# A change to a kernel

A Trainium2 kernel in Tile. Each change is traced through the code before it is run; then its result is given, and at the end why.

## The reference

~~~python
import numpy as np
import jax
import jax.numpy as jnp
def _softmax(x, axis=-1):
    return jax.nn.softmax(x, axis=axis)
def _gelu(x):
    return jax.nn.gelu(x, approximate=True)
def _silu(x):
    return jax.nn.silu(x)
def _sigmoid(x):
    return jax.nn.sigmoid(x)
def _layernorm(x, axis=-1, eps=1e-05):
    m = jnp.mean(x, axis=axis, keepdims=True)
    v = jnp.var(x, axis=axis, keepdims=True)
    return (x - m) / jnp.sqrt(v + eps)
def _scatter_add(tgt, idx, src, axis=0):
    return tgt.at[idx].add(src)
def _segment_sum(src, seg, n):
    return jax.ops.segment_sum(src, seg, n)
kernel_name = 'mk_flamingo_gated_d1_seqx_r4_0f3247'
def setup_inputs(seed: int=0):
    np.random.seed(seed)
    _w = jnp.asarray
    def _rec_inputs():
        import jax
        import jax.numpy as jnp
        _rk = jax.random.key(seed)
        x = -0.0003929 + 0.9999 * jax.random.normal(jax.random.fold_in(_rk, 1), (16, 112, 256), jnp.float32)
        _lenS = 112 - jax.random.randint(jax.random.fold_in(_rk, 7), (16,), 0, max(1, 112 // 4) + 1, jnp.int32)
        _lenS2 = 375 - jax.random.randint(jax.random.fold_in(_rk, 8), (16,), 0, max(1, 375 // 4) + 1, jnp.int32)
        _ctx_768P = jax.random.normal(jax.random.fold_in(_rk, 11), (16, 16, 192), jnp.float32)
        _ctx_768c = jax.random.dirichlet(jax.random.fold_in(_rk, 511), 0.3 * jnp.ones((16,), jnp.float32), (16, 375))
        _ctx_768t = jnp.einsum('bsk,bkd->bsd', _ctx_768c, _ctx_768P)
        _ctx_768t = _ctx_768t * jax.lax.rsqrt(jnp.mean(jnp.square(_ctx_768t)) + 1e-12) * 0.953939
        ctx_768 = 0.00095986 + 0.999812 * (_ctx_768t + 0.3 * jax.random.normal(jax.random.fold_in(_rk, 611), (16, 375, 192), jnp.float32))
        _validS = jnp.arange(112)[None, :] < _lenS[:, None]
        _validS2 = jnp.arange(375)[None, :] < _lenS2[:, None]
        _causal = jnp.tril(jnp.ones((112, 112), dtype=bool))
        mask_BxS2_bf1 = jnp.ones((16, 375), dtype=bool)
        _g = jax.random.normal(jax.random.fold_in(_rk, 9001), (2, 1), jnp.float32)
        _g = jnp.sign(_g) * jnp.maximum(jnp.abs(_g), 1.0) + (_g == 0) * 1.0
        g_xattn = _g[0]
        g_ffn = _g[1]
        return (x, ctx_768, mask_BxS2_bf1, g_xattn, g_ffn)
    x, ctx_768, mask_BxS2_bf1, g_xattn, g_ffn = _rec_inputs()
    def _L0_xattn_setup():
        import jax, jax.numpy as jnp
        import numpy as np
        DIM = 256
        CTX_DIM = 192
        HEADS = 16
        key = jax.random.key(seed)
        ks = jax.random.split(key, 7)
        B, N, M = (4, 1024, 64)
        x = jax.random.normal(ks[0], (B, N, DIM), dtype=jnp.float32)
        context = jax.random.normal(ks[1], (B, M, CTX_DIM), dtype=jnp.float32)
        context_mask = jnp.ones((B, M), dtype=bool)
        s_d = 1.0 / np.sqrt(DIM)
        s_c = 1.0 / np.sqrt(CTX_DIM)
        Wq = jax.random.normal(ks[2], (DIM, DIM), dtype=jnp.float32) * s_d
        Wk = jax.random.normal(ks[3], (CTX_DIM, DIM), dtype=jnp.float32) * s_c
        Wv = jax.random.normal(ks[4], (CTX_DIM, DIM), dtype=jnp.float32) * s_c
        Wo = jax.random.normal(ks[5], (DIM, DIM), dtype=jnp.float32) * s_d
        return {'x': x, 'context': context, 'context_mask': context_mask, 'Wq': Wq, 'Wk': Wk, 'Wv': Wv, 'Wo': Wo}
    _L0_xattn_all = _L0_xattn_setup()
    _L0_xattn_in = {k: v for k, v in _L0_xattn_all.items() if k in ('Wq', 'Wk', 'Wv', 'Wo')}
    del _L0_xattn_all
    def _L0_ffn_setup():
        import jax, jax.numpy as jnp
        import numpy as np
        D_MODEL, D_FF, N_EXPERTS, TOP_K = (256, 512, 8, 2)
        B, S = (2, 512)
        key = jax.random.key(seed)
        ks = jax.random.split(key, 6)
        sd = 1.0 / np.sqrt(D_MODEL)
        sf = 1.0 / np.sqrt(D_FF)
        return {'x': jax.random.normal(ks[0], (B, S, D_MODEL), jnp.float32), 'router_w': jax.random.normal(ks[1], (N_EXPERTS, D_MODEL), jnp.float32) * sd, 'gate_w': jax.random.normal(ks[2], (N_EXPERTS, D_MODEL, D_FF), jnp.float32) * sd, 'gate_b': jnp.zeros((N_EXPERTS, D_FF), jnp.float32), 'up_w': jax.random.normal(ks[3], (N_EXPERTS, D_MODEL, D_FF), jnp.float32) * sd, 'up_b': jnp.zeros((N_EXPERTS, D_FF), jnp.float32), 'down_w': jax.random.normal(ks[4], (N_EXPERTS, D_FF, D_MODEL), jnp.float32) * sf, 'down_b': jnp.zeros((N_EXPERTS, D_MODEL), jnp.float32)}
    _L0_ffn_all = _L0_ffn_setup()
    _L0_ffn_in = {k: v for k, v in _L0_ffn_all.items() if k in ('router_w', 'gate_w', 'gate_b', 'up_w', 'up_b', 'down_w', 'down_b')}
    del _L0_ffn_all
    return {'x': x, 'ctx_768': ctx_768, 'mask_BxS2_bf1': mask_BxS2_bf1, 'g_xattn': g_xattn, 'g_ffn': g_ffn, 'L0_xattn_Wq': _L0_xattn_in['Wq'], 'L0_xattn_Wk': _L0_xattn_in['Wk'], 'L0_xattn_Wv': _L0_xattn_in['Wv'], 'L0_xattn_Wo': _L0_xattn_in['Wo'], 'L0_ffn_router_w': _L0_ffn_in['router_w'], 'L0_ffn_gate_w': _L0_ffn_in['gate_w'], 'L0_ffn_gate_b': _L0_ffn_in['gate_b'], 'L0_ffn_up_w': _L0_ffn_in['up_w'], 'L0_ffn_up_b': _L0_ffn_in['up_b'], 'L0_ffn_down_w': _L0_ffn_in['down_w'], 'L0_ffn_down_b': _L0_ffn_in['down_b']}
def reference(x, ctx_768, mask_BxS2_bf1, g_xattn, g_ffn, L0_xattn_Wq, L0_xattn_Wk, L0_xattn_Wv, L0_xattn_Wo, L0_ffn_router_w, L0_ffn_gate_w, L0_ffn_gate_b, L0_ffn_up_w, L0_ffn_up_b, L0_ffn_down_w, L0_ffn_down_b):
    import jax
    import jax.numpy as jnp
    def _L0_xattn_ref(x, context, context_mask, Wq, Wk, Wv, Wo):
        import jax, jax.numpy as jnp
        import numpy as np
        DIM = 256
        CTX_DIM = 192
        HEADS = 16
        B, N, _ = x.shape
        M = context.shape[1]
        hd = DIM // HEADS
        scale = hd ** (-0.5)
        q = (x @ Wq).reshape(B, N, HEADS, hd).transpose(0, 2, 1, 3)
        k = (context @ Wk).reshape(B, M, HEADS, hd).transpose(0, 2, 1, 3)
        v = (context @ Wv).reshape(B, M, HEADS, hd).transpose(0, 2, 1, 3)
        scores = jnp.einsum('bhid,bhjd->bhij', q, k) * scale
        max_neg = -jnp.finfo(scores.dtype).max
        scores = jnp.where(context_mask[:, None, None, :], scores, max_neg)
        attn = jax.nn.softmax(scores, axis=-1)
        out = jnp.einsum('bhij,bhjd->bhid', attn, v)
        out = out.transpose(0, 2, 1, 3).reshape(B, N, DIM)
        return out @ Wo
    def _L0_ffn_ref(x, router_w, gate_w, gate_b, up_w, up_b, down_w, down_b):
        import jax, jax.numpy as jnp
        import numpy as np
        D_MODEL, D_FF, N_EXPERTS, TOP_K = (256, 512, 8, 2)
        B, S = (2, 512)
        b, s, d = x.shape
        xf = x.reshape(b * s, d)
        n = xf.shape[0]
        router_logits = xf @ router_w.T
        probs = jax.nn.softmax(router_logits, axis=-1)
        topv, topi = jax.lax.top_k(probs, TOP_K)
        mask = jnp.zeros_like(probs).at[jnp.arange(n)[:, None], topi].set(1.0)
        probs = probs * mask
        probs = probs / (probs.sum(axis=-1, keepdims=True) + 1e-09)
        g = jnp.einsum('nd,edf->nef', xf, gate_w) + gate_b
        u = jnp.einsum('nd,edf->nef', xf, up_w) + up_b
        h = jax.nn.silu(g) * u
        expert_out = jnp.einsum('nef,efd->ned', h, down_w) + down_b
        y = jnp.einsum('ne,ned->nd', probs, expert_out)
        return y.reshape(b, s, d)
    x = x + jnp.tanh(g_xattn[0]) * _L0_xattn_ref(_layernorm(x, axis=-1), ctx_768, mask_BxS2_bf1, L0_xattn_Wq, L0_xattn_Wk, L0_xattn_Wv, L0_xattn_Wo)
    x = x + jnp.tanh(g_ffn[0]) * _L0_ffn_ref(_layernorm(x, axis=-1), L0_ffn_router_w, L0_ffn_gate_w, L0_ffn_gate_b, L0_ffn_up_w, L0_ffn_up_b, L0_ffn_down_w, L0_ffn_down_b)
    return x
_drawn_inputs = setup_inputs
def setup_inputs(seed=0):
    import zlib
    import numpy as np
    out = dict(_drawn_inputs(seed))
    spreads = {'L0_ffn_gate_b': (0.0, 0.1), 'L0_ffn_up_b': (0.0, 0.1), 'L0_ffn_down_b': (0.0, 0.1)}
    factors = {}
    for name, (base, spread) in spreads.items():
        noise = np.random.default_rng([zlib.crc32(name.encode()), seed]).standard_normal(out[name].shape)
        drawn = base * np.exp(spread * noise) if base else spread * noise
        out[name] = jnp.asarray(drawn.astype(out[name].dtype))
    for name, factor in factors.items():
        out[name] = (out[name] * factor).astype(out[name].dtype)
    return out
~~~

## The kernel

This version passes the check below. Parts that the changes do not touch are left out, as marked.

~~~python
from contextlib import ExitStack
import concourse.bass as bass
import concourse.tile as tile
from concourse import mybir
# ... lines 5 to 10 stand in the diff
PSUM = bass.MemoryType.PSUM
def merge(*lists):
    order = [
        ((i + 0.5) / len(steps), n, i) for n, steps in enumerate(lists) for i in range(len(steps))
    ]
    for _, n, i in sorted(order):
        lists[n][i]()
@with_exitstack
def kernel_body(
    ctx: ExitStack,
    tc: tile.TileContext,
    x: bass.AP,
    ctxT: bass.AP,
    mask: bass.AP,
    g_xattn: bass.AP,
    g_ffn: bass.AP,
    wq: bass.AP,
# ... lines 28 to 31 left out
    gate_w: bass.AP,
    gate_bT: bass.AP,
    up_w: bass.AP,
    up_bT: bass.AP,
    down_w: bass.AP,
    down_b: bass.AP,
    out: bass.AP,
):
    nc = tc.nc
    B, N, D = x.shape
    C, M = ctxT.shape[1], ctxT.shape[2]
    H, HD = 16, 16
    E, _, F = gate_w.shape
    KD = D // 128
    C1 = C - 128
    NG = H // 4
    R_MAX, R_MASK = HD, HD + 1
# ... lines 49 to 54 stand in the diff
    EPS = 1e-5
    BIG = 1e30
# ... lines 57 to 80 stand in the diff
    nc.gpsimd.memset(mhalf, -0.5)
    gates = const.tile([128, 2], F32)
    nc.sync.dma_start(out=gates[:, 0:1], in_=g_xattn.partition_broadcast(128))
    nc.sync.dma_start(out=gates[:, 1:2], in_=g_ffn.partition_broadcast(128))
    tg = const.tile([128, 2], F32)
# ... lines 86 to 101 stand in the diff
        mv = small.tile([N, nc.vector.BN_AGGR_DIM], F32, name="mv", tag="mv")
        nc.vector.bn_aggr(mv, stats)
        ve = small.tile([N, 1], F32, name="ve", tag="ve")
        nc.vector.tensor_scalar_add(ve, mv[:, 1:2], EPS)
        rstd = small.tile([N, 1], F32, name="rstd", tag="rstd")
        nc.gpsimd.tensor_tensor(rstd, ve, mhalf[:N], ALU.pow)
# ... lines 108 to 132 stand in the diff
        load_ctx(0)
        wv0 = ac.tile([128, D], F32)
        nc.sync.dma_start(out=wv0, in_=wv[0:128])
        wv1 = ac.tile([C1 + 1, D], F32)
        nc.gpsimd.memset(wv1[C1 : C1 + 1], 0.0)
        nc.sync.dma_start(out=wv1[0:C1], in_=wv[128:C])
        wop = ac.tile([128, NG, D], F32)
        nc.gpsimd.memset(wop, 0.0)
        for r in range(4):
            nc.sync.dma_start(
# ... lines 143 to 152 stand in the diff
            wqp[:, :, 0:HD], stage_q.rearrange("p k (h d) -> p (k h) d", d=HD)
        )
        wk0 = ac.tile([128, H, 32], F32)
        nc.gpsimd.memset(wk0, 0.0)
        nc.gpsimd.tensor_copy(
            wk0[:, :, 0:HD], stage_k[:, 0, :].rearrange("p (h d) -> p h d", d=HD)
        )
        wk1 = ac.tile([C1 + 1, H, 32], F32)
        nc.gpsimd.memset(wk1, 0.0)
        nc.gpsimd.tensor_copy(
            wk1[:C1, :, 0:HD], stage_k[:C1, 1, :].rearrange("p (h d) -> p h d", d=HD)
        )
        nc.gpsimd.memset(wk1[C1 : C1 + 1, :, R_MASK : R_MASK + 1], 1.0)
        id4 = ident.rearrange("p (r d) -> p r d", d=32)
        row_max = ac.tile([128, 1], F32)
        nc.vector.reduce_sum(row_max, id4[:, :, R_MAX], axis=AX.X)
        row_mask = ac.tile([128, 1], F32)
        nc.vector.reduce_sum(row_mask, id4[:, :, R_MASK], axis=AX.X)
        spread = ac.tile([128, 4, 32], F32)
        nc.vector.tensor_copy(
            spread, id4[:, :, R_MAX : R_MAX + 1].to_broadcast([128, 4, 32])
        )
        valid = ac.tile([B, 1], F32)
        nc.vector.reduce_max(valid, mu, axis=AX.X)
        valid_b = ac.tile([B, 128], F32)
        nc.vector.tensor_copy(valid_b, valid.to_broadcast([B, 128]))
        vps = ps_m.tile([128, 512], F32, name="vps", tag="m")
        nc.tensor.transpose(vps[:, :B], valid_b, ident[:B, :B])
        q_scale = ac.tile([128, B], F32)
# ... lines 182 to 193 stand in the diff
                xns[b] = a2.tile([N, D], F32, name=f"xn_{b}", tag="xn")
                layernorm(xs[b // GB][:, b % GB, :], xns[b])
            return run
        def before(b):
            s = st[b] = {}
            steps = []
            vt, mt = v_sb[b % 2], m_sb[b % 2]
# ... lines 201 to 206 stand in the diff
                    nc.tensor.transpose(
                        ps[:, k * N : (k + 1) * N],
                        xns[b][:, k * 128 : (k + 1) * 128],
                        ident[:N, :N],
                    )
                s["xnT"] = a2.tile([128, KD, N], F32, name=f"xnT_{b}", tag="xnT")
                nc.scalar.copy(s["xnT"].rearrange("p k n -> p (k n)"), ps[:, : KD * N])
            def qproj():
                ps = ps_m.tile([128, 512], F32, name=f"q_{b}", tag="m")
                for g in range(NG):
                    for k in range(KD):
                        nc.tensor.matmul(
                            ps[:, g * N : (g + 1) * N],
# ... lines 220 to 222 left out
                            stop=(k == KD - 1),
# ... lines 224 to 233 left out
            def kproj(g):
                def run():
                    c0, c1 = ctx_tiles[b]
                    if g == 0:
                        s["k"] = a2.tile([128, NG, M], F32, name=f"k_{b}", tag="k")
                    ps = ps_m.tile([128, 512], F32, name=f"kp_{b}_{g}", tag="m")
# ... lines 240 to 249 left out
            def vproj(c):
                def run():
                    c0, c1 = ctx_tiles[b]
                    ps = ps_m.tile([128, 512], F32, name=f"vp_{b}_{c}", tag="m")
# ... lines 254 to 265 left out
            def row_maxima(g, r):
                def run():
                    ps = ps_s.tile([128, 512], F32, name=f"s_{b}_{g}_{r}", tag="s")
                    rows = slice(32 * r, 32 * r + 32)
# ... lines 270 to 280 left out
            def q_less_max():
                ps = ps_m.tile([128, 512], F32, name=f"mt_{b}", tag="m")
# ... lines 283 to 290 left out
            steps += [load, xt, qproj]
            for g in range(NG):
                steps.append(kproj(g))
                if g < NKC:
                    steps.append(vproj(g))
                steps += [row_maxima(g, r) for r in range(4)]
                if g == 1 and b + 1 < B:
                    steps.append(norm(b + 1))
            steps.append(q_less_max)
            return steps
        def after(b):
            s = st[b]
            steps = []
            vt = v_sb[b % 2]
            pts = {}
            def scores(rp, c):
# ... lines 307 to 317 stand in the diff
                            rows = slice(32 * r, 32 * r + 32)
                            nc.tensor.matmul(
                                pss[r][:KC, g * N : (g + 1) * N],
                                lhsT=s["k"][rows, g, c * KC : (c + 1) * KC],
                                rhs=s["q2"][rows, g * N : (g + 1) * N],
                                start=True,
# ... lines 324 to 351 stand in the diff
            s = st[b]
            blk, bi = b // GB, b % GB
            xb = xs[blk][:, bi, :]
            def normalise():
                dps = ps_m.tile([128, 512], F32, name=f"d_{b}", tag="m")
                nc.tensor.matmul(
                    dps[:, : NG * N],
                    lhsT=spread.rearrange("p r d -> p (r d)"),
                    rhs=s["osb"],
# ... lines 361 to 369 stand in the diff
                for g in range(NG):
                    nc.tensor.matmul(
                        ps[:N, :D],
                        lhsT=s["on"][:, g * N : (g + 1) * N],
                        rhs=wop[:, g, :],
                        start=(g == 0),
                        stop=(g == NG - 1),
                    )
                nc.vector.scalar_tensor_tensor(
# ... lines 379 to 410 stand in the diff
                nc.vector.reduce_max(mx, lg, axis=AX.X)
                ex = small.tile([N, GB, E], F32, name="ex", tag="ex")
                nc.vector.tensor_tensor(ex, lg, wide(mx), ALU.subtract)
                nc.scalar.activation(ex, ex, AF.Exp)
                sm = small.tile([N, GB], F32, name="sm", tag="sm")
                nc.vector.reduce_sum(sm, ex, axis=AX.X)
                nc.vector.reciprocal(sm, sm)
                pr = small.tile([N, GB, E], F32, name="pr", tag="pr")
                nc.vector.tensor_tensor(pr, ex, wide(sm), ALU.mult)
                full = [N, GB, E, E]
                others = pr.unsqueeze(2).to_broadcast(full)
                own = pr.unsqueeze(3).to_broadcast(full)
                eq = small.tile(full, F32, name="eq", tag="eq", bufs=2)
                nc.vector.tensor_tensor(eq, others, own, ALU.is_equal)
                nc.vector.tensor_tensor(
                    eq, eq, tri.unsqueeze(1).to_broadcast(full), ALU.mult
                )
                gt = small.tile(full, F32, name="gt", tag="gt", bufs=2)
                nc.vector.tensor_tensor(gt, others, own, ALU.is_gt)
                nc.vector.tensor_tensor(gt, gt, eq, ALU.add)
                rank = small.tile([N, GB, E], F32, name="rank", tag="rank")
                nc.vector.reduce_sum(rank, gt, axis=AX.X)
                top = small.tile([N, GB, E], F32, name="top", tag="top")
                nc.vector.scalar_tensor_tensor(top, rank, 1.5, pr, ALU.is_lt, ALU.mult)
                tot = small.tile([N, GB], F32, name="tot", tag="tot")
# ... lines 436 to 453 stand in the diff
                    nc.tensor.matmul(
                        pb[:N, :D],
                        lhsT=pT[:, i * N : (i + 1) * N],
                        rhs=db,
# ... lines 458 to 464 stand in the diff
            return steps
        norm(0)()
        for b in range(-1, B + 1):
            merge(
                before(b + 1) if b + 1 < B else [],
# ... lines 470 to 539 stand in the diff
    from concourse.bass_utils import run_bass_kernel_spmd
    def bias_rows(a):
        e, f = a.shape
        return a.reshape(e * f // 128, 128).T
    a = {k: np.asarray(v) for k, v in inputs.items()}
    given = {
        "x": a["x"],
        "ctxT": a["ctx_768"].transpose(0, 2, 1),
        "mask": a["mask_BxS2_bf1"].view(np.uint8),
# ... lines 549 to 554 left out
        "routerT": a["L0_ffn_router_w"].T,
# ... lines 556 to 564 left out
    for name, v in given.items():
        v = np.ascontiguousarray(v)
        arrays[f"in_{name}_dram"] = v
        args.append(
            nc.dram_tensor(
# ... lines 570 to 572 left out
    args.append(nc.dram_tensor("out_dram", a["x"].shape, F32, kind="ExternalOutput").ap())
# ... lines 574 to 577 left out
~~~

## The check

Each version is built for the chip and then run in the instruction-level simulator with its race detector on. The run must end, and the outputs must be finite and agree with the reference within bounds. A version can fail by a data race, a semaphore race, a deadlock, NaN or inf, wrong values, a read of memory that it has not written, or a refusal by the build. The simulator fills memory that was never written with NaN and refuses most reads of bytes that still belong to an earlier tile. Tile gives a tile its slot at its first write; tiles of one tag take their slots in the order in which the code first writes them, while other ready work may be reordered; a deadlock over slots is found when the kernel is built.

## Change 1, to the kernel above

~~~diff
--- before.py
+++ after.py
@@ -5,6 +5,7 @@
 from concourse.masks import make_identity
 from concourse._compat import with_exitstack
 F32 = mybir.dt.float32
+I32 = mybir.dt.int32
 AF = mybir.ActivationFunctionType
 ALU = mybir.AluOpType
 AX = mybir.AxisListType
@@ -49,6 +50,13 @@
     KC = 125
     NKC = M // KC
     NF = F // 128
+    T = B * N
+    TOP = 2
+    BLK = 128
+    CAP = T
+    NBLK = TOP * T // BLK + E - 1
+    BMAX = CAP // BLK
+    W = D + 2
     GB = 4
     NB = B // GB
     TB = GB * N
@@ -57,24 +65,25 @@
     const = ctx.enter_context(tc.tile_pool(name="const", bufs=1))
     xp = ctx.enter_context(tc.tile_pool(name="xp", bufs=1))
     small = ctx.enter_context(tc.tile_pool(name="small", bufs=4))
-    wpool = ctx.enter_context(tc.tile_pool(name="w", bufs=3))
-    xs = [xp.tile([N, GB, D], F32, name=f"xs{i}", tag=f"xs{i}") for i in range(NB)]
-    xn2T = [xp.tile([128, KD, TB], F32, name=f"xn2T{i}", tag=f"xn2T{i}") for i in range(NB)]
-    probs = [xp.tile([N, GB, E], F32, name=f"probs{i}", tag=f"probs{i}") for i in range(NB)]
-    acc = [xp.tile([N, GB, D], F32, name=f"acc{i}", tag=f"acc{i}") for i in range(NB)]
+    wpool = ctx.enter_context(tc.tile_pool(name="w", bufs=1))
+    dram = ctx.enter_context(tc.tile_pool(name="dram", bufs=1, space=bass.MemoryType.DRAM))
+    xs = {}
     def load_x(i):
+        xs[i] = xp.tile([N, GB, D], F32, name=f"xs{i}", tag="xs", bufs=2)
         nc.sync.dma_start(
             out=xs[i], in_=x[i * GB : (i + 1) * GB].rearrange("b p d -> p b d")
         )
+    routed = dram.tile([E * CAP, W], F32, name="routed", tag="routed")
+    total = dram.tile([T + BLK, D], F32, name="total", tag="total")
+    bias_d = dram.tile([E, 2, F], F32, name="bias_d", tag="bias_d")
     load_x(0)
+    wg = wpool.tile([128, E, KD, F], F32, name="wg", tag="wg")
+    wu = wpool.tile([128, E, KD, F], F32, name="wu", tag="wu")
+    wd = wpool.tile([128, E, NF, D], F32, name="wd", tag="wd")
     def load_w(e):
-        wg = wpool.tile([128, KD, F], F32, name=f"wg{e}", tag="wg")
-        nc.sync.dma_start(out=wg, in_=gate_w[e].rearrange("(k p) f -> p k f", p=128))
-        wu = wpool.tile([128, KD, F], F32, name=f"wu{e}", tag="wu")
-        nc.sync.dma_start(out=wu, in_=up_w[e].rearrange("(k p) f -> p k f", p=128))
-        wd = wpool.tile([128, NF, D], F32, name=f"wd{e}", tag="wd")
-        nc.sync.dma_start(out=wd, in_=down_w[e].rearrange("(k p) d -> p k d", p=128))
-        return wg, wu, wd
+        nc.sync.dma_start(out=wg[:, e], in_=gate_w[e].rearrange("(k p) f -> p k f", p=128))
+        nc.sync.dma_start(out=wu[:, e], in_=up_w[e].rearrange("(k p) f -> p k f", p=128))
+        nc.sync.dma_start(out=wd[:, e], in_=down_w[e].rearrange("(k p) d -> p k d", p=128))
     ident = const.tile([128, 128], F32)
     make_identity(nc, ident)
     mhalf = const.tile([128, 1], F32)
@@ -86,16 +95,39 @@
     nc.scalar.activation(tg, gates, AF.Tanh)
     rwT = const.tile([128, KD, E], F32)
     nc.sync.dma_start(out=rwT, in_=routerT.rearrange("(k p) e -> p k e", p=128))
-    gb = const.tile([128, E * NF], F32)
-    nc.sync.dma_start(out=gb, in_=gate_bT)
-    ub = const.tile([128, E * NF], F32)
-    nc.sync.dma_start(out=ub, in_=up_bT)
     db = const.tile([E, D], F32)
     nc.sync.dma_start(out=db, in_=down_b)
     tri = const.tile([N, E, E], F32)
     nc.gpsimd.memset(tri, 0.0)
     for e in range(1, E):
         nc.gpsimd.memset(tri[:, e, 0:e], 1.0)
+    ones = const.tile([128, 128], F32)
+    nc.gpsimd.memset(ones, 1.0)
+    ahead = const.tile([N, N], F32)
+    nc.gpsimd.affine_select(
+        out=ahead, in_=ones[:N, :N], compare_op=ALU.is_gt, fill=0.0, base=0,
+        pattern=[[1, N]], channel_multiplier=-1,
+    )
+    region = const.tile([N, GB, E], F32)
+    for e in range(E):
+        nc.gpsimd.memset(region[:, :, e : e + 1], float(e * CAP))
+    number_i = const.tile([N, B], I32)
+    nc.gpsimd.iota(number_i, pattern=[[N, B]], base=0, channel_multiplier=1)
+    number = const.tile([N, B], F32)
+    nc.gpsimd.tensor_copy(number, number_i)
+    lane_i = const.tile([128, 1], I32)
+    nc.gpsimd.iota(lane_i, pattern=[[0, 1]], base=0, channel_multiplier=1)
+    lane = const.tile([128, 1], F32)
+    nc.gpsimd.tensor_copy(lane, lane_i)
+    index_i = const.tile([128, NBLK], I32)
+    nc.gpsimd.iota(index_i, pattern=[[1, NBLK]], base=0, channel_multiplier=0)
+    index = const.tile([128, NBLK], F32)
+    nc.gpsimd.tensor_copy(index, index_i)
+    routed_n = const.tile([N, E], F32)
+    nc.gpsimd.memset(routed_n, 0.0)
+    clear = const.tile([128, D], F32)
+    nc.gpsimd.memset(clear, 0.0)
+    nc.gpsimd.dma_start(out=total[T : T + BLK], in_=clear)
     def layernorm(src, dst):
         stats = small.tile([N, nc.vector.BN_STATS_DIM], F32, name="stats", tag="stats")
         nc.vector.bn_stats(stats, src)
@@ -108,25 +140,28 @@
         nc.vector.tensor_scalar(dst, src, mv[:, 0:1], rstd, ALU.subtract, ALU.mult)
     with tc.tile_pool(name="aconst", bufs=1) as ac, tc.tile_pool(
         name="a2", bufs=2
-    ) as a2, tc.tile_pool(name="pt", bufs=6) as ptp, tc.tile_pool(
+    ) as a2, tc.tile_pool(name="pt", bufs=3) as ptp, tc.tile_pool(
         name="ps_s", bufs=2, space=PSUM
     ) as ps_s, tc.tile_pool(name="ps_t", bufs=3, space=PSUM) as ps_t, tc.tile_pool(
         name="ps_m", bufs=2, space=PSUM
     ) as ps_m, tc.tile_pool(name="ps_o", bufs=1, space=PSUM) as ps_o:
-        stage_q = a2.tile([128, KD, D], F32, name="stage_q", tag="stage")
+        stage_q = a2.tile([128, KD, D], F32, name="stage_q", tag="k")
         nc.sync.dma_start(out=stage_q, in_=wq.rearrange("(k p) d -> p k d", p=128))
-        stage_k = a2.tile([128, KD, D], F32, name="stage_k", tag="stage")
+        stage_k = a2.tile([128, KD, D], F32, name="stage_k", tag="k")
         nc.sync.dma_start(out=stage_k[:, 0, :], in_=wk[0:128])
         nc.sync.dma_start(out=stage_k[:C1, 1, :], in_=wk[128:C])
+        stage_b = a2.tile([128, 2, E * NF], F32, name="stage_b", tag="stage_b", bufs=1)
+        nc.sync.dma_start(out=stage_b[:, 0, :], in_=gate_bT)
+        nc.sync.dma_start(out=stage_b[:, 1, :], in_=up_bT)
         ctx_tiles = {}
         mu = ac.tile([B, M], mybir.dt.uint8)
         nc.sync.dma_start(out=mu, in_=mask)
         mb = ac.tile([B, M], F32)
         nc.vector.tensor_scalar(mb, mu, 1.0, BIG, ALU.subtract, ALU.mult)
         def load_ctx(b):
-            c0 = a2.tile([128, M], F32, name=f"c0_{b}", tag="c0", bufs=3)
+            c0 = a2.tile([128, M], F32, name=f"c0_{b}", tag="c0", bufs=2)
             nc.sync.dma_start(out=c0, in_=ctxT[b, 0:128])
-            c1 = a2.tile([C1 + 1, M], F32, name=f"c1_{b}", tag="c1", bufs=3)
+            c1 = a2.tile([C1 + 1, M], F32, name=f"c1_{b}", tag="c1", bufs=2)
             nc.sync.dma_start(out=c1[0:C1], in_=ctxT[b, 128:C])
             nc.sync.dma_start(out=c1[C1 : C1 + 1], in_=mb[b : b + 1])
             ctx_tiles[b] = (c0, c1)
@@ -143,10 +178,8 @@
                 out=wop[32 * r : 32 * r + HD],
                 in_=wo.rearrange("(g r d) n -> r d g n", r=4, d=HD)[r],
             )
-        for i in range(1, NB):
-            load_x(i)
+        load_x(1)
         load_ctx(1)
-        ws = [load_w(e) for e in range(2)]
         wqp = ac.tile([128, KD * H, 32], F32)
         nc.gpsimd.memset(wqp, 0.0)
         nc.gpsimd.tensor_copy(
@@ -182,12 +215,21 @@
         nc.vector.tensor_scalar_mul(q_scale, vps[:, :B], HD**-0.5)
         q_bias = ac.tile([128, B], F32)
         nc.vector.tensor_scalar_mul(q_bias, vps[:, :B], row_mask)
+        for i in range(2):
+            bps = ps_m.tile([128, 512], F32, name=f"bps{i}", tag="m")
+            nc.tensor.transpose(bps[: E * NF, :128], stage_b[:, i, :], ident)
+            bsb = a2.tile([E * NF, 128], F32, name=f"bsb{i}", tag="bsb", bufs=1)
+            nc.vector.tensor_copy(bsb, bps[: E * NF, :128])
+            nc.sync.dma_start(
+                out=bias_d[:, i, :].rearrange("e (k p) -> e k p", p=128), in_=bsb
+            )
         v_sb = [ac.tile([KC, NKC, H, 32], F32, name=f"v{i}", tag=f"v{i}") for i in range(2)]
         m_sb = [ac.tile([N, NG, 4, 32], F32, name=f"m{i}", tag=f"m{i}") for i in range(2)]
         for i in range(2):
             nc.gpsimd.memset(v_sb[i], 1.0)
             nc.gpsimd.memset(m_sb[i], 0.0)
         st = {}
+        rows, lgs = {}, {}
         xns = {}
         def norm(b):
             def run():
@@ -201,6 +243,10 @@
             def load():
                 if b + 2 < B:
                     load_ctx(b + 2)
+                if b % GB == 0 and 0 < b // GB < NB - 1:
+                    load_x(b // GB + 1)
+                if b % 2 == 0:
+                    load_w(b // 2)
             def xt():
                 ps = ps_m.tile([128, 512], F32, name=f"xt_{b}", tag="m")
                 for k in range(KD):
@@ -307,11 +353,8 @@
                 def run():
                     rs = (2 * rp, 2 * rp + 1)
                     pss = {}
+                    pts[rp, c] = ptp.tile([KC, 2, NG * N], F32, name=f"pt_{b}_{rp}_{c}", tag="pt")
                     for r in rs:
-                        if c == 0:
-                            pts[r] = ptp.tile(
-                                [KC, NKC, NG * N], F32, name=f"pt_{b}_{r}", tag="pt"
-                            )
                         pss[r] = ps_t.tile([128, 512], F32, name=f"st_{b}_{r}_{c}", tag="st")
                     for g in range(NG):
                         for r in rs:
@@ -324,28 +367,30 @@
                                 stop=True,
                             )
                     for r in rs:
-                        nc.scalar.activation(pts[r][:, c, :], pss[r][:KC, : NG * N], AF.Exp)
+                        nc.scalar.activation(pts[rp, c][:, r % 2, :], pss[r][:KC, : NG * N], AF.Exp)
                 return run
-            def values(g):
+            def values(rp, c):
                 def run():
-                    if g == 0:
+                    if rp == 0 and c == 0:
                         s["o"] = ps_o.tile([128, 512], F32, name=f"o_{b}", tag="o")
-                    for c in range(NKC):
-                        for r in range(4):
+                    for g in range(NG):
+                        for r in (2 * rp, 2 * rp + 1):
                             nc.tensor.matmul(
                                 s["o"][32 * r : 32 * r + 32, g * N : (g + 1) * N],
                                 lhsT=vt[:, c, 4 * g + r, :],
-                                rhs=pts[r][:, c, g * N : (g + 1) * N],
-                                start=(c == 0),
+                                rhs=pts[rp, c][:, r % 2, g * N : (g + 1) * N],
+                                start=(c == 0 and g == 0),
                                 stop=(c == NKC - 1),
                                 skip_group_check=True,
                             )
                 return run
             def evacuate():
-                s["osb"] = a2.tile([128, NG * N], F32, name=f"osb_{b}", tag="osb")
+                s["osb"] = a2.tile([128, NG * N], F32, name=f"osb_{b}", tag="osb", bufs=1)
                 nc.scalar.copy(s["osb"], s["o"][:, : NG * N])
-            steps += [scores(rp, c) for rp in range(2) for c in range(NKC)]
-            steps += [values(g) for g in range(NG)]
+            steps += [scores(0, c) for c in range(NKC)]
+            for c in range(NKC):
+                steps += [scores(1, c), values(0, c)]
+            steps += [values(1, c) for c in range(NKC)]
             steps.append(evacuate)
             return steps
         def last(b):
@@ -361,9 +406,9 @@
                     start=True,
                     stop=True,
                 )
-                rd = a2.tile([128, NG * N], F32, name=f"rd_{b}", tag="rd")
+                rd = a2.tile([128, NG * N], F32, name=f"rd_{b}", tag="rd", bufs=1)
                 nc.vector.reciprocal(rd, dps[:, : NG * N])
-                s["on"] = a2.tile([128, NG * N], F32, name=f"on_{b}", tag="on")
+                s["on"] = a2.tile([128, NG * N], F32, name=f"on_{b}", tag="on", bufs=1)
                 nc.gpsimd.tensor_tensor(s["on"], s["osb"], rd, ALU.mult)
             def project():
                 ps = ps_m.tile([128, 512], F32, name=f"pr_{b}", tag="m")
@@ -379,32 +424,33 @@
                     xb, ps[:N, :D], tg[:N, 0:1], xb, ALU.mult, ALU.add
                 )
             def norm2():
-                s["xn2"] = a2.tile([N, D], F32, name=f"xn2_{b}", tag="xn2")
-                layernorm(xb, s["xn2"])
+                if bi == 0:
+                    rows[blk] = [
+                        a2.tile([N, GB, W], F32, name=f"row{k}_{blk}", tag=f"row{k}", bufs=1)
+                        for k in range(TOP)
+                    ]
+                    lgs[blk] = a2.tile([N, GB, E], F32, name=f"lgs_{blk}", tag="lgs", bufs=1)
+                layernorm(xb, rows[blk][0][:, bi, :D])
+                nc.gpsimd.tensor_copy(rows[blk][1][:, bi, :D], rows[blk][0][:, bi, :D])
             def x2t():
                 ps = ps_m.tile([128, 512], F32, name=f"x2t_{b}", tag="m")
                 for k in range(KD):
                     nc.tensor.transpose(
                         ps[:, k * N : (k + 1) * N],
-                        s["xn2"][:, k * 128 : (k + 1) * 128],
+                        rows[blk][0][:, bi, k * 128 : (k + 1) * 128],
                         ident[:N, :N],
                     )
-                nc.scalar.copy(
-                    xn2T[blk][:, :, bi * N : (bi + 1) * N],
-                    ps[:, : KD * N].rearrange("p (k n) -> p k n", k=KD),
-                )
+                rt = a2.tile([128, KD, N], F32, name=f"rt_{b}", tag="rt", bufs=1)
+                nc.scalar.copy(rt.rearrange("p k n -> p (k n)"), ps[:, : KD * N])
+                lp = ps_m.tile([128, 512], F32, name=f"lg_{b}", tag="m")
+                for k in range(KD):
+                    nc.tensor.matmul(
+                        lp[:N, :E], lhsT=rt[:, k, :], rhs=rwT[:, k, :],
+                        start=(k == 0), stop=(k == KD - 1),
+                    )
+                nc.vector.tensor_copy(lgs[blk][:, bi, :], lp[:N, :E])
             def route():
-                ps = ps_m.tile([128, 512], F32, name=f"lg_{blk}", tag="m")
-                for i in range(GB):
-                    for k in range(KD):
-                        nc.tensor.matmul(
-                            ps[:N, i * E : (i + 1) * E],
-                            lhsT=xn2T[blk][:, k, i * N : (i + 1) * N],
-                            rhs=rwT[:, k, :],
-                            start=(k == 0),
-                            stop=(k == KD - 1),
-                        )
-                lg = ps[:N, : GB * E].rearrange("p (b e) -> p b e", e=E)
+                lg = lgs[blk]
                 def wide(t):
                     return t.unsqueeze(2).to_broadcast([N, GB, E])
                 mx = small.tile([N, GB], F32, name="mx", tag="mx")
@@ -436,18 +482,73 @@
                 nc.vector.reduce_sum(tot, top, axis=AX.X)
                 nc.vector.tensor_scalar_add(tot, tot, 1e-9)
                 nc.vector.reciprocal(tot, tot)
-                nc.vector.tensor_tensor(probs[blk], top, wide(tot), ALU.mult)
+                pv = small.tile([N, TOP, GB, E], F32, name="pv", tag="pv", bufs=2)
+                nc.vector.tensor_tensor(pv[:, 0], top, wide(tot), ALU.mult)
+                ch = small.tile([N, TOP, GB, E], F32, name="ch", tag="ch", bufs=2)
+                nc.vector.tensor_scalar(ch[:, 0], rank, 0.5, None, ALU.is_lt)
+                sel = small.tile([N, GB, E], F32, name="sel", tag="sel")
+                nc.vector.tensor_scalar(sel, rank, 1.5, None, ALU.is_lt)
+                nc.vector.tensor_tensor(ch[:, 1], sel, ch[:, 0], ALU.subtract)
+                upto = small.tile([N, GB, E], F32, name="upto", tag="upto")
+                nc.vector.tensor_copy(upto[:, 0], routed_n)
+                for i in range(1, GB):
+                    nc.vector.tensor_tensor(upto[:, i], upto[:, i - 1], sel[:, i - 1], ALU.add)
+                nc.vector.tensor_tensor(routed_n, upto[:, GB - 1], sel[:, GB - 1], ALU.add)
+                pos = ps_m.tile([128, 512], F32, name=f"pos_{blk}", tag="m")
+                for k, (w, r) in enumerate(((ahead, sel), (ones[:N, :N], upto))):
+                    nc.tensor.matmul(
+                        pos[:N, : GB * E],
+                        lhsT=w,
+                        rhs=r.rearrange("p b e -> p (b e)"),
+                        start=(k == 0),
+                        stop=(k == 1),
+                    )
+                nc.vector.tensor_tensor(
+                    pv[:, 1],
+                    pos[:N, : GB * E].rearrange("p (b e) -> p b e", e=E),
+                    region,
+                    ALU.add,
+                )
+                slot = small.tile([N, TOP, GB], I32, name="slot", tag="slot", bufs=2)
+                for k in range(TOP):
+                    both = small.tile([N, 2, GB, E], F32, name="both", tag="both", bufs=2)
+                    nc.vector.tensor_tensor(
+                        both, pv, ch[:, k].unsqueeze(1).to_broadcast([N, 2, GB, E]), ALU.mult
+                    )
+                    picked = small.tile([N, 2, GB], F32, name="picked", tag="picked")
+                    nc.vector.reduce_sum(picked, both, axis=AX.X)
+                    row = rows[blk][k]
+                    nc.vector.tensor_scalar(
+                        row[:, :, D], picked[:, 0], tg[:N, 1:2], None, ALU.mult
+                    )
+                    nc.vector.tensor_copy(
+                        row[:, :, D + 1], number[:, blk * GB : (blk + 1) * GB]
+                    )
+                    nc.vector.tensor_copy(slot[:, k], picked[:, 1])
+                for i in range(GB):
+                    for k in range(TOP):
+                        ins = nc.gpsimd.indirect_dma_start(
+                            out=routed,
+                            out_offset=bass.IndirectOffsetOnAxis(slot[:, k, i : i + 1], 0),
+                            in_=rows[blk][k][:, i, :],
+                            in_offset=None,
+                        )
+                        tc.declare_no_dep(
+                            ins.ins, group="routed", reason="no two tokens share a row"
+                        )
+                        tc.add_to_no_dep_group("routed", ins.ins)
+                s["probs"] = pv
             def down_bias():
                 ps = ps_m.tile([128, 512], F32, name=f"pT_{blk}", tag="m")
                 for i in range(GB):
                     nc.tensor.matmul(
                         ps[:E, i * N : (i + 1) * N],
-                        lhsT=probs[blk][:, i, :],
+                        lhsT=s["probs"][:, 0, i, :],
                         rhs=ident[:N, :N],
                         start=True,
                         stop=True,
                     )
-                pT = small.tile([E, TB], F32, name="pT", tag="pT", bufs=2)
+                pT = small.tile([E, TB], F32, name="pT", tag="pT", bufs=1)
                 nc.scalar.copy(pT, ps[:E, :TB])
                 for i in range(GB):
                     pb = ps_m.tile([128, 512], F32, name=f"pb_{blk}_{i}", tag="m")
@@ -458,7 +559,14 @@
                         start=True,
                         stop=True,
                     )
-                    nc.scalar.copy(acc[blk][:, i, :], pb[:N, :D])
+                    xi = xs[blk][:, i, :]
+                    nc.vector.scalar_tensor_tensor(
+                        xi, pb[:N, :D], tg[:N, 1:2], xi, ALU.mult, ALU.add
+                    )
+                nc.sync.dma_start(
+                    out=total[blk * TB : (blk + 1) * TB].rearrange("(b p) d -> p b d", p=N),
+                    in_=xs[blk],
+                )
             steps = [normalise, project, norm2, x2t]
             if bi == GB - 1:
                 steps += [route, down_bias]
@@ -470,70 +578,187 @@
                 after(b) if 0 <= b < B else [],
                 last(b - 1) if b > 0 else [],
             )
-    with tc.tile_pool(name="h", bufs=2) as hp, tc.tile_pool(
-        name="sg", bufs=3
-    ) as sgp, tc.tile_pool(name="ps_g", bufs=2, space=PSUM) as ps_g, tc.tile_pool(
-        name="ps_u", bufs=3, space=PSUM
-    ) as ps_u, tc.tile_pool(name="ps_d", bufs=3, space=PSUM) as ps_d:
-        def hidden(e, blk):
-            wg, wu, _ = ws[e]
-            h = hp.tile([128, NF, TB], F32, name=f"h_{e}_{blk}", tag="h")
+    with tc.tile_pool(name="plan", bufs=1) as plan, tc.tile_pool(
+        name="rows", bufs=3
+    ) as rp, tc.tile_pool(name="h", bufs=2) as hp, tc.tile_pool(
+        name="ps_g", bufs=2, space=PSUM
+    ) as ps_g, tc.tile_pool(name="ps_x", bufs=2, space=PSUM) as ps_x, tc.tile_pool(
+        name="ps_d", bufs=2, space=PSUM
+    ) as ps_d:
+        cps = ps_d.tile([128, 512], F32, name="cps", tag="d")
+        nc.tensor.matmul(cps[:, :E], lhsT=ones[:N, :], rhs=routed_n, start=True, stop=True)
+        count = plan.tile([128, E], F32)
+        nc.vector.tensor_copy(count, cps[:, :E])
+        full = [128, E, BMAX]
+        more = plan.tile(full, F32)
+        nc.vector.scalar_tensor_tensor(
+            more,
+            index[:, :BMAX].unsqueeze(1).to_broadcast(full),
+            float(BLK),
+            count.unsqueeze(2).to_broadcast(full),
+            ALU.mult,
+            ALU.is_lt,
+        )
+        nb = plan.tile([128, E], F32)
+        nc.vector.reduce_sum(nb, more, axis=AX.X)
+        end = plan.tile([128, E], F32)
+        nc.vector.tensor_copy(end[:, 0:1], nb[:, 0:1])
+        for e in range(1, E):
+            nc.vector.tensor_tensor(
+                end[:, e : e + 1], end[:, e - 1 : e], nb[:, e : e + 1], ALU.add
+            )
+        full = [128, NBLK, E]
+        def by_expert(t):
+            return t.unsqueeze(1).to_broadcast(full)
+        past = plan.tile(full, F32)
+        nc.vector.tensor_tensor(
+            past, by_expert(end), index.unsqueeze(2).to_broadcast(full), ALU.is_le
+        )
+        expert = plan.tile([128, NBLK], F32)
+        nc.vector.reduce_sum(expert, past, axis=AX.X)
+        work = plan.tile(full, F32)
+        nc.vector.tensor_tensor(work, past, by_expert(nb), ALU.mult)
+        before_n = plan.tile([128, NBLK], F32)
+        nc.vector.reduce_sum(before_n, work, axis=AX.X)
+        which = plan.tile([128, NBLK], F32)
+        nc.vector.tensor_tensor(which, index, before_n, ALU.subtract)
+        own = plan.tile(full, F32)
+        nc.vector.tensor_scalar(own[:, :, 0:1], past[:, :, 0:1], -1.0, 1.0, ALU.mult, ALU.add)
+        nc.vector.tensor_tensor(
+            own[:, :, 1:E], past[:, :, 0 : E - 1], past[:, :, 1:E], ALU.subtract
+        )
+        nc.vector.tensor_tensor(work, own, by_expert(count), ALU.mult)
+        rows_n = plan.tile([128, NBLK], F32)
+        nc.vector.reduce_sum(rows_n, work, axis=AX.X)
+        left = plan.tile([128, NBLK], F32)
+        nc.vector.scalar_tensor_tensor(
+            left, which, -float(BLK), rows_n, ALU.mult, ALU.add
+        )
+        valid = plan.tile([128, NBLK], mybir.dt.uint8)
+        nc.vector.tensor_tensor(
+            valid, lane.to_broadcast([128, NBLK]), left, ALU.is_lt
+        )
+        nc.vector.tensor_scalar(expert, expert, float(E - 1), None, ALU.min)
+        nc.vector.tensor_scalar(
+            which, which, float(BMAX - 1), float(BLK), ALU.min, ALU.mult
+        )
+        nc.vector.scalar_tensor_tensor(
+            which, expert, float(CAP), which, ALU.mult, ALU.add
+        )
+        expert_i = plan.tile([128, NBLK], I32)
+        nc.vector.tensor_copy(expert_i, expert)
+        first_i = plan.tile([128, NBLK], I32)
+        nc.vector.tensor_copy(first_i, which)
+        spare = plan.tile([128, 1], F32)
+        nc.vector.tensor_scalar(spare, lane, float(T), None, ALU.add)
+        st = {}
+        PE, SP = mybir.EngineType.PE, mybir.EngineType.SP
+        def load(j):
+            s = st[j] = {}
+            at = nc.values_load(
+                first_i[0:1, j : j + 1], engines=[SP], min_val=0, max_val=E * CAP - BLK
+            )
+            ex = nc.values_load(
+                expert_i[0:1, j : j + 1], engines=[SP], min_val=0, max_val=E - 1
+            )
+            s["x"] = rp.tile([BLK, W], F32, name=f"x_{j}", tag="x")
+            nc.sync.dma_start(out=s["x"], in_=routed[bass.ds(at, BLK), :])
+            s["b"] = rp.tile([BLK, 2, F], F32, name=f"b_{j}", tag="b")
+            nc.sync.dma_start(
+                out=s["b"],
+                in_=bias_d[bass.ds(ex, 1)]
+                .rearrange("o k f -> o (k f)")
+                .partition_broadcast(BLK)
+                .rearrange("p o (k f) -> p (o k) f", k=2),
+            )
+        def turn(j):
+            s = st[j]
+            ps = ps_x.tile([128, 512], F32, name=f"xt_{j}", tag="t")
+            for k in range(KD):
+                nc.tensor.transpose(
+                    ps[:, k * BLK : (k + 1) * BLK], s["x"][:, k * 128 : (k + 1) * 128], ident
+                )
+            s["xT"] = rp.tile([128, KD, BLK], F32, name=f"xT_{j}", tag="xT")
+            nc.scalar.copy(s["xT"].rearrange("p k n -> p (k n)"), ps[:, : KD * BLK])
+            to = rp.tile([BLK, 1], F32, name=f"to_{j}", tag="to")
+            nc.vector.tensor_copy(to, spare)
+            nc.vector.copy_predicated(to, valid[:, j : j + 1], s["x"][:, D + 1 : D + 2])
+            s["to"] = rp.tile([BLK, 1], I32, name=f"toi_{j}", tag="toi", bufs=5)
+            nc.vector.tensor_copy(s["to"], to)
+            s["p"] = rp.tile([BLK, 1], F32, name=f"p_{j}", tag="p", bufs=5)
+            nc.vector.tensor_copy(s["p"], s["x"][:, D : D + 1])
+        def hidden(j):
+            s = st[j]
+            ex = nc.values_load(
+                expert_i[0:1, j : j + 1], engines=[PE], min_val=0, max_val=E - 1
+            )
+            s["e"] = ex
+            ps = ps_g.tile([128, 2, 512], F32, name=f"gu_{j}", tag="gu")
+            for i, w in enumerate((wg, wu)):
+                for k in range(KD):
+                    nc.tensor.matmul(
+                        ps[:, i, :F],
+                        lhsT=s["xT"][:, k, :],
+                        rhs=w[:, bass.ds(ex, 1), k, :].rearrange("p o f -> p (o f)"),
+                        start=(k == 0),
+                        stop=(k == KD - 1),
+                    )
+            gu = hp.tile([BLK, 2, F], F32, name=f"gu_{j}", tag="gu")
+            for i in range(2):
+                nc.vector.tensor_tensor(gu[:, i], ps[:, i, :F], s["b"][:, i], ALU.add)
+            sg = hp.tile([BLK, F], F32, name=f"sg_{j}", tag="sg")
+            nc.scalar.activation(sg, gu[:, 0], AF.Silu)
+            s["h"] = hp.tile([BLK, F], F32, name=f"h_{j}", tag="h")
+            nc.vector.tensor_tensor(s["h"], sg, gu[:, 1], ALU.mult)
+        def turn_h(j):
+            s = st[j]
+            ps = ps_x.tile([128, 512], F32, name=f"ht_{j}", tag="t")
             for f in range(NF):
-                cols = slice(f * 128, (f + 1) * 128)
-                i = e * NF + f
-                pg = ps_g.tile([128, 512], F32, name=f"pg_{e}_{blk}_{f}", tag="g")
-                pu = ps_u.tile([128, 512], F32, name=f"pu_{e}_{blk}_{f}", tag="u")
-                for w, p in ((wg, pg), (wu, pu)):
-                    for k in range(KD):
-                        nc.tensor.matmul(
-                            p[:, :TB],
-                            lhsT=w[:, k, cols],
-                            rhs=xn2T[blk][:, k, :],
-                            start=(k == 0),
-                            stop=(k == KD - 1),
-                        )
-                sg = sgp.tile([128, TB], F32, name=f"sg_{e}_{blk}_{f}", tag="sg")
-                nc.scalar.activation(sg, pg[:, :TB], AF.Silu, bias=gb[:, i : i + 1])
-                nc.vector.scalar_tensor_tensor(
-                    h[:, f, :], pu[:, :TB], ub[:, i : i + 1], sg, ALU.add, ALU.mult
+                nc.tensor.transpose(
+                    ps[:, f * BLK : (f + 1) * BLK], s["h"][:, f * 128 : (f + 1) * 128], ident
                 )
-            return h
-        def down(e, blk, h):
-            wd = ws[e][2]
-            a = acc[blk]
-            for i in range(GB):
-                pd = ps_d.tile([128, 512], F32, name=f"pd_{e}_{blk}_{i}", tag="d")
-                for f in range(NF):
-                    nc.tensor.matmul(
-                        pd[:N, :D],
-                        lhsT=h[:, f, i * N : (i + 1) * N],
-                        rhs=wd[:, f, :],
-                        start=(f == 0),
-                        stop=(f == NF - 1),
-                    )
-                nc.vector.scalar_tensor_tensor(
-                    a[:, i, :], pd[:N, :D], probs[blk][:, i, e : e + 1], a[:, i, :],
-                    ALU.mult, ALU.add,
+            s["hT"] = hp.tile([128, NF, BLK], F32, name=f"hT_{j}", tag="hT")
+            nc.scalar.copy(s["hT"].rearrange("p k n -> p (k n)"), ps[:, : NF * BLK])
+        def down(j):
+            s = st[j]
+            pd = ps_d.tile([128, 512], F32, name=f"pd_{j}", tag="d")
+            for f in range(NF):
+                nc.tensor.matmul(
+                    pd[:, :D],
+                    lhsT=s["hT"][:, f, :],
+                    rhs=wd[:, bass.ds(s["e"], 1), f, :].rearrange("p o d -> p (o d)"),
+                    start=(f == 0),
+                    stop=(f == NF - 1),
                 )
-            if e == E - 1:
-                af = a.rearrange("p b d -> p (b d)")
-                nc.vector.scalar_tensor_tensor(
-                    af, af, tg[:N, 1:2], xs[blk].rearrange("p b d -> p (b d)"),
-                    ALU.mult, ALU.add,
-                )
-                nc.sync.dma_start(
-                    out=out[blk * GB : (blk + 1) * GB].rearrange("b p d -> p b d"), in_=a
-                )
-        pending = None
-        for e in range(E):
-            if e + 2 < E:
-                ws.append(load_w(e + 2))
-            for blk in range(NB):
-                h = hidden(e, blk)
-                if pending is not None:
-                    down(*pending)
-                pending = (e, blk, h)
-        down(*pending)
+            y = hp.tile([BLK, D], F32, name=f"y_{j}", tag="y")
+            nc.vector.tensor_scalar(y, pd[:, :D], s["p"], None, ALU.mult)
+            nc.gpsimd.indirect_dma_start(
+                out=total,
+                out_offset=bass.IndirectOffsetOnAxis(s["to"], 0),
+                in_=y,
+                in_offset=None,
+                compute_op=ALU.add,
+            )
+        with tc.manual_schedule(engines={PE, SP}):
+            load(0)
+            load(1)
+            turn(0)
+            for j in range(NBLK + 2):
+                if j + 2 < NBLK:
+                    load(j + 2)
+                if j < NBLK:
+                    hidden(j)
+                if j + 1 < NBLK:
+                    turn(j + 1)
+                if 0 <= j - 2:
+                    down(j - 2)
+                if 0 <= j - 1 < NBLK:
+                    turn_h(j - 1)
+        ot = out.rearrange("b n d -> (b n) d")
+        for i in range(NB):
+            nc.sync.dma_start(
+                out=ot[i * TB : (i + 1) * TB], in_=total[i * TB : (i + 1) * TB]
+            )
 def kernel(**inputs):
     import numpy as np
     import concourse.bacc as bacc
~~~

### Trace

**1. The diff, hunk by hunk.**
- Constants: T=1792, CAP=1792, NBLK=28+7=35, BMAX=14, W=258.
- All expert weights become resident (`wg`, `wu`, `wd`). `xs` becomes one tag with bufs=2. DRAM tiles `routed`, `total`, `bias_d` appear.
- New consts: `ones`, `ahead`, `region`, `number`, `lane`, `index`, `routed_n`, `clear`.
- Attention: smaller bufs, staging under tag `k`, biases transposed into `bias_d`, `load_x` and `load_w` inside `load`, P tiles per (rp, c), values split by c with a new `start`.
- `norm2`, `x2t`, `route`: row tiles, logits in SBUF, slots, indirect scatter. `down_bias` adds to `xs` and stores to `total`.
- Second phase: a block plan, then 35 blocks with register-held expert and row offsets, and accumulating scatters into `total`.

**2. SBUF in the attention phase, in bytes per partition.**
- Weights: 3 × 32768 = 98304. `xs`: 8192. `small`: about 11584. `const`: about 4608.
- `ac`: v 12288, m 4096, wop 4096, wqp 4096, wk 4096, wv 2048, mask tiles 1888, small ones 1248, total 33856.
- `a2`, printed tags: k 12032, c0 and c1 6016, stage_b and bsb 768, xn 2048, xnT 1792, osb/rd/on 5376, rows 8256, lgs and rt 1024, total 37312. `pt`: 3 × 3584 = 10752.
- Sum 204608, against about 212,800. Left-out lines hold the q tiles. Two double-buffered tags of 1792 would add 7168, giving 211776. That fits by about 1,000, but the full total cannot be formed from the printed lines. A space refusal remains possible.

**3. PSUM.** Attention: 2+3+2+1 = 8 banks. Second phase: `ps_g` has two tiles of two banks, `ps_x` 2, `ps_d` 2, again 8. Each matmul stays in one bank, since `ps[:, i, :F]` is 2 KiB.

**4. Does the new `start` lose sums?** For rp=0, c=0, g=0, r=0 the matmul clears the bank's bits on partitions 0-31, and r=1 clears 32-63. At g=1 the bits of columns 112-223 are clear, so it overwrites. At c=1 and c=2 everything adds. rp=1 clears only its own quadrants. The Trainium skill's PSUM page gives the cleared region as bank × written quadrants, so `start=(c == 0 and g == 0)` is exactly what the c-outer order needs.

**5. Slots of `pt`, bufs=3.** First writes run (0,0),(0,1),(0,2),(1,0). The fourth waits for `values(0,0)`, which stands later in code. That step needs only pt(0,0), `vt` and the `o` bank. The score matmuls of (1,0) hold two `st` banks and do not feed it. No cycle.

**6. Slots of `xs`, bufs=2.** xs2 is requested in `before(4)` (trip 3). xs0 is last read by the store to `total` in `last(3)` (trip 4), also on SP. Could the load block SP ahead of that store? A load without a slot is not ready, and other ready work can pass it. Nothing `last(3)` needs comes from xs2, whose first reader `norm(8)` runs in trip 6. xs3, from `before(8)`, repeats this with xs1. `c0` and `c1` with two bufs behave the same way: context 2 waits for the projections of context 0.

**7. Routing arithmetic.** `affine_select` keeps n > p, so `ahead` counts earlier lanes. `ones` × `upto` counts earlier batches. `routed_n` is read before its update. Adding e·1792 gives unique slots up to 14335, exact in fp32. `ch[:,0]` is rank 0 and `ch[:,1]` is rank 1, so both rows get distinct destinations, which supports `declare_no_dep`. Whether a reader of `routed` still waits for every group member is builder behaviour; the declared group names only the scatters. Column D gets prob × tanh, and D+1 gets b·112+p.

**8. Plan.** `past` marks e with end ≤ j, and its sum is the expert. `own` at e=0 is 1−past, later the difference. Surplus block: `past` is all ones, so expert 8 clamps to 7, rows_n=0 and left ≤ 0, hence no valid lane. The largest offset is 7·1792+13·128 = 14208 = E·CAP−BLK. In bounds. The block count is at most 28+7 = 35.

**9. Bias store.** `bsb` is [32,128] and the destination view is [8,4,128]: same count and order, different rank. No printed line shows whether the builder demands equal ranks. The order e·4+k matches `bias_rows`.

**10. Manual order on PE and SP.** Trip 0: load(2), hidden(0), turn(1). Trip 1: load(3) takes x0/b0's slot, whose readers turn(0) and hidden(0) are earlier. Trip 17: load(19), hidden(17), turn(18), down(15), turn_h(16); h17 takes h15's slot, whose reader ran in trip 16. `toi` lives from turn(j) to down(j), four tiles, within bufs=5. Last trip 36: down(34). turn_h(34) ran in trip 35. No cycle.

**11. Accumulating scatter.** A token's two adds fall in different blocks, both written through `out=total`, so the dependency tracker orders them. Inside one DMA, valid rows are distinct tokens and the rest go to T+lane, also distinct. That meets the DMA page's rule on repeated indices. `clear` initialises the spare rows, and the `xs` stores initialise the others.

**12. Does a block read unwritten rows of `routed`?** Yes: with a count near 448, the fourth block holds 64 filled rows and 64 rows nobody wrote. If DRAM is filled with NaN, `s["x"]` has NaN lanes. `copy_predicated` keeps them out of `to`, so their target is a spare row. In the matmul, lane m of `xT` reaches only output row m, so NaN stays in its lane through h and y and lands in `total[T:]`, never copied out.

**13. Can the transpose spread it?** As an arithmetic product with the identity, NaN·0 would poison valid lanes. The PSUM page says transposes write the input dtype uncast, which suggests data movement, though it does not treat NaN. A strict finiteness check on intermediates would still object. This is the sharpest risk.

**14. Operands.** GpSimd touches SBUF only. Each DVE instruction has at most one PSUM tensor input, for instance `ps[:, i, :F]` with `s["b"]`. The uint8 mask and both int32 index tiles are written before use.

**15. Weighing.** Arithmetic, slots and accumulation close. Still open are the NaN filler in the tail rows of `routed` (E first if it is met), the tight space sum and the bias store's rank. The riskiest access is the load of `routed[bass.ds(at, BLK), :]`, contained by `nc.vector.copy_predicated(to, valid[:, j : j + 1], ...)`. The forecast is a narrow pass.

Verdict before the run: it passes the check (chance of passing: 57 in 100).

### Result

The version produced NaN or inf.

~~~text
NonfiniteError: routed_69 has 13416 nan elements, 40.625%
~~~

## Trying a fix

Step 12 found this fault and step 13 its finiteness risk. The message's 13416 elements at 40.625% mean 33024 read, one 128 by 258 block; 13416 / 258 gives 52 unwritten tail rows behind 76 written ones. Every block that `load` may read has to be initialised.

~~~diff
--- before.py
+++ after.py
@@ -126,7 +126,9 @@
     routed_n = const.tile([N, E], F32)
     nc.gpsimd.memset(routed_n, 0.0)
-    clear = const.tile([128, D], F32)
+    clear = const.tile([128, W], F32)
     nc.gpsimd.memset(clear, 0.0)
-    nc.gpsimd.dma_start(out=total[T : T + BLK], in_=clear)
+    nc.gpsimd.dma_start(out=total[T : T + BLK], in_=clear[:, :D])
+    for i in range(E * CAP // BLK):
+        nc.sync.dma_start(out=routed[i * BLK : (i + 1) * BLK], in_=clear)
     def layernorm(src, dst):
         stats = small.tile([N, nc.vector.BN_STATS_DIM], F32, name="stats", tag="stats")
~~~

The 112 stores cover all 14336 rows of `routed`, so an unfilled lane reads zeros and its `p` is zero. They stand before the scatters and outside their no-dependency group, so their edges to the scatters should remain. `clear` grows by 8 bytes per partition before padding. The main risks are a store-to-scatter edge lost through the group, a tight space total, or a fault in the accumulating scatters that the NaN hid. Chance of passing: 76 in 100.

The patched version passed the check.

The run confirms that initialising `routed` ends the NaN report, and no later fault showed; it was not run on a chip. The patch cures: blocks of `routed` are read with every row defined. The order it adds, zeros before scatters, is needed. It zeroes all 14336 rows where only those outside the scatters lack a value, and `clear` takes a little more space. `total[T : T + BLK]` was already cleared, so it needs no mending.

## Why change 1 failed

The deciding rule comes from the check and the message: never-written memory holds NaN, and the DMA's operand is tested when read, before `copy_predicated` can discard anything. Before the change nothing was scattered into rows and read back in fixed blocks.

Chip harm is not settled. Stale finite rows stay in their lanes and end in spare rows of `total`. Stale NaN would pass through `nc.tensor.transpose`, which the Trainium skill's TensorE page describes as a product with the identity.

The trace in hindsight. Step 12 found the unwritten rows, but then judged only whether NaN could reach `out`. Step 13 said a strict check on intermediates would object, yet step 15 forecast a narrow pass. What was assumed without support is that containment later in the code excuses the read. The check lists NaN or inf and a read of unwritten memory as failures by themselves. `load` has no row limit, so the fault was certain for any expert count not divisible by 128. Step 8 found the surplus blocks in bounds and without valid lanes, but missed that they are loaded too: they read the region of expert 7 from its first block on, and can reach rows that no scatter wrote.

The 64 filled rows of step 12 were an example, and its "If DRAM is filled with NaN" hedged a stated fact.

The other doubts of step 15, SBUF space and the bias store's rank, remain in the patched version, which builds and runs, so neither was a fault. The sums of step 2 recount correctly.

To carry over. When a change scatters rows into a DRAM buffer and reads it back in fixed-size blocks, check that every row that any block reads was written before the load, in partly filled blocks and in surplus ones; masking those lanes later does not excuse the read in this checker.
